# First version of a hand-synchronised four-layer graph network kernel (normalised bilinear attention, masked multi-head attention, GAT, GCN) with resident activations

A Trainium2 kernel in raw Bass, reviewed for correctness before it was run.

## The reference

~~~python
import numpy as np
import jax
import jax.numpy as jnp
def _softmax(x, axis=-1):
    return jax.nn.softmax(x, axis=axis)
def _gelu(x):
    return jax.nn.gelu(x, approximate=True)
def _silu(x):
    return jax.nn.silu(x)
def _sigmoid(x):
    return jax.nn.sigmoid(x)
def _layernorm(x, axis=-1, eps=1e-05):
    m = jnp.mean(x, axis=axis, keepdims=True)
    v = jnp.var(x, axis=axis, keepdims=True)
    return (x - m) / jnp.sqrt(v + eps)
def _scatter_add(tgt, idx, src, axis=0):
    return tgt.at[idx].add(src)
def _segment_sum(src, seg, n):
    return jax.ops.segment_sum(src, seg, n)
kernel_name = 'mk_adj_preln_d4_adj_r2_8a1602'
def setup_inputs(seed: int=0):
    np.random.seed(seed)
    _w = jnp.asarray
    def _rec_inputs():
        import jax
        import jax.numpy as jnp
        _gk = jax.random.key(seed)
        x = 7.22e-05 + 1 * jax.random.normal(jax.random.fold_in(_gk, 1), (64, 128, 256), jnp.float32)
        _a = jax.random.bernoulli(jax.random.fold_in(_gk, 2), 0.0625, (128, 128))
        _af = _a.astype(jnp.float32)
        adj = _af
        return (x, adj)
    x, adj = _rec_inputs()
    def _L0_gnn_setup():
        import jax, jax.numpy as jnp
        import numpy as np
        B, N, D = (8, 1024, 256)
        key = jax.random.key(seed)
        k1, k2, k3, k4, k5 = jax.random.split(key, 5)
        neuron_states = jax.random.normal(k1, (B, N, D), dtype=jnp.float32)
        adjacency = jax.random.randint(k2, (N, N), 0, 2).astype(jnp.float32)
        scale = 1.0 / np.sqrt(D)
        Wq = jax.random.normal(k3, (D, D), dtype=jnp.float32) * scale
        Wk = jax.random.normal(k4, (D, D), dtype=jnp.float32) * scale
        Wv = jax.random.normal(k5, (D, D), dtype=jnp.float32) * scale
        return {'neuron_states': neuron_states, 'adjacency': adjacency, 'Wq': Wq, 'Wk': Wk, 'Wv': Wv}
    _L0_gnn_all = _L0_gnn_setup()
    _L0_gnn_in = {k: v for k, v in _L0_gnn_all.items() if k in ('Wq', 'Wk', 'Wv')}
    del _L0_gnn_all
    def _L1_gnn_setup():
        import jax, jax.numpy as jnp
        import numpy as np
        B, N, D, H = (4, 1024, 256, 8)
        HD = D // H
        key = jax.random.key(seed)
        ks = jax.random.split(key, 10)
        x = jax.random.normal(ks[0], (B, N, D), dtype=jnp.float32)
        adj = (jax.random.uniform(ks[1], (N, N)) < 0.1).astype(jnp.float32)
        s = 1.0 / np.sqrt(D)
        Wq = jax.random.normal(ks[2], (D, D), dtype=jnp.float32) * s
        Wk = jax.random.normal(ks[3], (D, D), dtype=jnp.float32) * s
        Wv = jax.random.normal(ks[4], (D, D), dtype=jnp.float32) * s
        Wo = jax.random.normal(ks[5], (D, D), dtype=jnp.float32) * s
        bq = jnp.zeros((D,), jnp.float32)
        bk = jnp.zeros((D,), jnp.float32)
        bv = jnp.zeros((D,), jnp.float32)
        bo = jnp.zeros((D,), jnp.float32)
        return {'x': x, 'adj': adj, 'Wq': Wq, 'bq': bq, 'Wk': Wk, 'bk': bk, 'Wv': Wv, 'bv': bv, 'Wo': Wo, 'bo': bo}
    _L1_gnn_all = _L1_gnn_setup()
    _L1_gnn_in = {k: v for k, v in _L1_gnn_all.items() if k in ('Wq', 'bq', 'Wk', 'bk', 'Wv', 'bv', 'Wo', 'bo')}
    del _L1_gnn_all
    def _L2_gnn_setup():
        import jax, jax.numpy as jnp
        import numpy as np
        ALPHA = 0.2
        key = jax.random.key(seed)
        k0, k1, k2, k3 = jax.random.split(key, 4)
        B, N, C, F = (64, 512, 256, 256)
        x = jax.random.normal(k0, (B, N, C), dtype=jnp.float32)
        W = jax.random.normal(k1, (C, F), dtype=jnp.float32) * (1.414 / np.sqrt(C + F))
        a = jax.random.normal(k2, (2 * F, 1), dtype=jnp.float32) * (1.414 / np.sqrt(2 * F + 1))
        beta = jnp.ones((1,), dtype=jnp.float32)
        mask = (jax.random.uniform(k3, (N, N)) < 0.3).astype(jnp.float32)
        return {'x': x, 'W': W, 'a': a, 'beta': beta, 'mask': mask}
    _L2_gnn_all = _L2_gnn_setup()
    _L2_gnn_in = {k: v for k, v in _L2_gnn_all.items() if k in ('W', 'a', 'beta')}
    del _L2_gnn_all
    def _L3_gnn_setup():
        import jax, jax.numpy as jnp
        import numpy as np
        B, N, F_IN, F_OUT = (16, 1024, 256, 256)
        key = jax.random.key(seed)
        k1, k2, k3 = jax.random.split(key, 3)
        x = jax.random.normal(k1, (B, N, F_IN), dtype=jnp.float32)
        adj = jax.random.uniform(k2, (N, N), dtype=jnp.float32)
        bound = np.sqrt(6.0 / F_OUT)
        weight = jax.random.uniform(k3, (F_IN, F_OUT), dtype=jnp.float32, minval=-bound, maxval=bound)
        bias = jnp.zeros((F_OUT,), dtype=jnp.float32)
        return {'x': x, 'adj': adj, 'weight': weight, 'bias': bias}
    _L3_gnn_all = _L3_gnn_setup()
    _L3_gnn_in = {k: v for k, v in _L3_gnn_all.items() if k in ('weight', 'bias')}
    del _L3_gnn_all
    return {'x': x, 'adj': adj, 'L0_gnn_Wq': _L0_gnn_in['Wq'], 'L0_gnn_Wk': _L0_gnn_in['Wk'], 'L0_gnn_Wv': _L0_gnn_in['Wv'], 'L1_gnn_Wq': _L1_gnn_in['Wq'], 'L1_gnn_bq': _L1_gnn_in['bq'], 'L1_gnn_Wk': _L1_gnn_in['Wk'], 'L1_gnn_bk': _L1_gnn_in['bk'], 'L1_gnn_Wv': _L1_gnn_in['Wv'], 'L1_gnn_bv': _L1_gnn_in['bv'], 'L1_gnn_Wo': _L1_gnn_in['Wo'], 'L1_gnn_bo': _L1_gnn_in['bo'], 'L2_gnn_W': _L2_gnn_in['W'], 'L2_gnn_a': _L2_gnn_in['a'], 'L2_gnn_beta': _L2_gnn_in['beta'], 'L3_gnn_weight': _L3_gnn_in['weight'], 'L3_gnn_bias': _L3_gnn_in['bias']}
def reference(x, adj, L0_gnn_Wq, L0_gnn_Wk, L0_gnn_Wv, L1_gnn_Wq, L1_gnn_bq, L1_gnn_Wk, L1_gnn_bk, L1_gnn_Wv, L1_gnn_bv, L1_gnn_Wo, L1_gnn_bo, L2_gnn_W, L2_gnn_a, L2_gnn_beta, L3_gnn_weight, L3_gnn_bias):
    import jax
    import jax.numpy as jnp
    def _L0_gnn_ref(neuron_states, adjacency, Wq, Wk, Wv):
        import jax, jax.numpy as jnp
        import numpy as np
        B, N, D = (8, 1024, 256)
        q = jnp.einsum('bnd,ed->bne', neuron_states, Wq)
        k = jnp.einsum('bnd,ed->bne', neuron_states, Wk)
        v = jnp.einsum('bnd,ed->bne', neuron_states, Wv)
        rel = jnp.einsum('bnd,bmd->bnm', q, k)
        rel = adjacency.T[None, :, :] * rel
        rel = rel / jnp.linalg.norm(rel, axis=2, keepdims=True)
        return jnp.einsum('bnm,bmd->bnd', rel, v)
    def _L1_gnn_ref(x, adj, Wq, bq, Wk, bk, Wv, bv, Wo, bo):
        import jax, jax.numpy as jnp
        import numpy as np
        B, N, D, H = (4, 1024, 256, 8)
        HD = D // H
        b, n, d = x.shape
        q = (x @ Wq + bq).reshape(b, n, H, HD)
        k = (x @ Wk + bk).reshape(b, n, H, HD)
        v = (x @ Wv + bv).reshape(b, n, H, HD)
        scores = jnp.einsum('bqhd,bkhd->bhqk', q, k) / jnp.sqrt(jnp.float32(HD))
        scores = scores + (1.0 - adj)[None, None, :, :] * -1000000000.0
        attn = jax.nn.softmax(scores, axis=-1)
        out = jnp.einsum('bhqk,bkhd->bqhd', attn, v).reshape(b, n, d)
        return out @ Wo + bo
    def _L2_gnn_ref(x, W, a, beta, mask):
        import jax, jax.numpy as jnp
        import numpy as np
        ALPHA = 0.2
        F_ = W.shape[1]
        h = jnp.einsum('bnc,cf->bnf', x, W)
        a1, a2 = (a[:F_, 0], a[F_:, 0])
        s1 = jnp.einsum('bnf,f->bn', h, a1)
        s2 = jnp.einsum('bnf,f->bn', h, a2)
        e = jax.nn.leaky_relu(s1[:, :, None] + s2[:, None, :], negative_slope=ALPHA)
        e = e * mask[None, :, :]
        att = jax.nn.softmax(e, axis=2)
        h_prime = jnp.einsum('bij,bjf->bif', att, h)
        return jax.nn.elu(h_prime + beta * h)
    def _L3_gnn_ref(x, adj, weight, bias):
        import jax, jax.numpy as jnp
        import numpy as np
        B, N, F_IN, F_OUT = (16, 1024, 256, 256)
        deg = adj.sum(axis=1)
        deg_inv_sqrt = jnp.where(deg > 0, jax.lax.rsqrt(deg), 0.0)
        norm_adj = adj * deg_inv_sqrt[:, None] * deg_inv_sqrt[None, :]
        support = jnp.einsum('bni,io->bno', x, weight)
        output = jnp.einsum('nm,bmo->bno', norm_adj, support)
        return output + bias
    h = jnp.maximum(_layernorm(x, axis=-1), 0.0)
    x = x + _L0_gnn_ref(h, adj, L0_gnn_Wq, L0_gnn_Wk, L0_gnn_Wv)
    h = jnp.maximum(_layernorm(x, axis=-1), 0.0)
    x = x + _L1_gnn_ref(h, adj, L1_gnn_Wq, L1_gnn_bq, L1_gnn_Wk, L1_gnn_bk, L1_gnn_Wv, L1_gnn_bv, L1_gnn_Wo, L1_gnn_bo)
    h = jnp.maximum(_layernorm(x, axis=-1), 0.0)
    x = x + _L2_gnn_ref(h, L2_gnn_W, L2_gnn_a, L2_gnn_beta, adj)
    h = jnp.maximum(_layernorm(x, axis=-1), 0.0)
    x = x + _L3_gnn_ref(h, adj, L3_gnn_weight, L3_gnn_bias)
    return x
_drawn_inputs = setup_inputs
def setup_inputs(seed=0):
    import zlib
    import numpy as np
    out = dict(_drawn_inputs(seed))
    spreads = {'L1_gnn_bq': (0.0, 0.8),
     'L1_gnn_bk': (0.0, 0.8),
     'L1_gnn_bv': (0.0, 0.1),
     'L1_gnn_bo': (0.0, 0.1),
     'L3_gnn_bias': (0.0, 0.1)}
    factors = {'L2_gnn_a': 8.0}
    for name, (base, spread) in spreads.items():
        noise = np.random.default_rng([zlib.crc32(name.encode()), seed]).standard_normal(out[name].shape)
        drawn = base * np.exp(spread * noise) if base else spread * noise
        out[name] = jnp.asarray(drawn.astype(out[name].dtype))
    for name, factor in factors.items():
        out[name] = (out[name] * factor).astype(out[name].dtype)
    return out
~~~

## The kernel

A first version; none has passed the check yet.

The kernel keeps all 64 graphs in SBUF (`xs`) and runs four pre-norm residual layers over them in 16 groups of four, with the five engines ordered only by explicit semaphores. It folds weights where algebra allows: `Wq^T Wk` into one matrix, `bv` through `Wo` into the output bias, the attention vectors into `W`, `beta` onto the diagonal of the attention matrix, and ELU's -1 into the last bias. Wide projections use float32r operands split into hi and lo parts, with three product terms to recover fp32 accuracy. Each layer prepares the next group's layer norm while the current group is still in the matmul and softmax stages.

~~~python
from contextlib import ExitStack
import concourse.bass as bass
from concourse import mybir
ALU = mybir.AluOpType
ACT = mybir.ActivationFunctionType
F32 = mybir.dt.float32
F32R = mybir.dt.float32r
AX_X = mybir.AxisListType.X
def four_layer_graph_kernel(nc, x, adj, L0_gnn_Wq, L0_gnn_Wk, L0_gnn_Wv,
                            L1_gnn_Wq, L1_gnn_bq, L1_gnn_Wk, L1_gnn_bk, L1_gnn_Wv, L1_gnn_bv,
                            L1_gnn_Wo, L1_gnn_bo, L2_gnn_W, L2_gnn_a, L2_gnn_beta,
                            L3_gnn_weight, L3_gnn_bias, out):
    B, N, D = x.shape
    P = 128
    GB = 4
    G = B // GB
    C = D // P
    GN = GB * N
    GD = GB * D
    H = 8
    HD = D // H
    R = P // HD
    PB = 2
    NP = B // PB
    EPS = 1e-05
    ALPHA = 0.2
    BIG = 1000000000.0
    TINY = 1e-30
    assert N == P and GN == 512 and C == 2 and R == 4
    ctx = ExitStack()
    with ctx:
        def sb(name, shape, dt=F32):
            return ctx.enter_context(nc.sbuf_tensor(name, shape, dt))
        def sem(name):
            return ctx.enter_context(nc.semaphore(name))
        ps = ctx.enter_context(nc.psum_tensor("ps", [P, 8, 512], F32))
        xs = sb("xs", [P, B * D])
        adj_n = sb("adj_n", [P, N])
        ident = sb("ident", [P, P])
        ones = sb("ones", [P, P])
        maskb = sb("maskb", [P, N])
        beta_i = sb("beta_i", [P, N])
        beta_c = sb("beta_c", [P, 1])
        deg = sb("deg", [P, 1])
        deg_pos = sb("deg_pos", [P, 1])
        deg_safe = sb("deg_safe", [P, 1])
        deg_pow = sb("deg_pow", [P, 1])
        dis = sb("dis", [P, 1])
        adj_s = sb("adj_s", [P, N])
        norm_adj_t = sb("norm_adj_t", [P, N])
        expo = sb("expo", [P, 8])
        eps_c = sb("eps_c", [P, GB])
        bo_row = sb("bo_row", [P, D])
        b3_row = sb("b3_row", [P, D])
        bq_c = sb("bq_c", [P, C])
        bqs_c = sb("bqs_c", [P, C])
        bk_c = sb("bk_c", [P, C])
        bv_c = sb("bv_c", [P, C])
        bv_rep = sb("bv_rep", [P, C, P])
        a_row = sb("a_row", [P, 2, D])
        wq0 = sb("wq0", [P, C, D])
        wk0 = sb("wk0", [P, C, D])
        wv0 = sb("wv0", [P, C, D])
        wstage = sb("wstage", [P, 4, C, D])
        w_o = sb("w_o", [P, C, D])
        w2x = sb("w2x", [P, C, D + 2])
        w2c = sb("w2c", [P, C, 2])
        w2junk = sb("w2junk", [P, D])
        w2rep = sb("w2rep", [P, C, P])
        m_hi, m_lo = sb("m_hi", [P, C, D], F32R), sb("m_lo", [P, C, D], F32R)
        v0_hi, v0_lo = sb("v0_hi", [P, C, D], F32R), sb("v0_lo", [P, C, D], F32R)
        q1_hi, q1_lo = sb("q1_hi", [P, C, D], F32R), sb("q1_lo", [P, C, D], F32R)
        k1_hi, k1_lo = sb("k1_hi", [P, C, D], F32R), sb("k1_lo", [P, C, D], F32R)
        v1_hi, v1_lo = sb("v1_hi", [P, C, D], F32R), sb("v1_lo", [P, C, D], F32R)
        w3_hi, w3_lo = sb("w3_hi", [P, C, D], F32R), sb("w3_lo", [P, C, D], F32R)
        w2_hi, w2_lo = sb("w2_hi", [P, C, D + 2], F32R), sb("w2_lo", [P, C, D + 2], F32R)
        s2_hi, s2_lo = sb("s2_hi", [P, C, P], F32R), sb("s2_lo", [P, C, P], F32R)
        st = sb("st", [P, GB, 6])
        st_seen = sb("st_seen", [P, 1])
        mv = sb("mv", [P, GB, 2])
        veps = sb("veps", [P, GB])
        rstd = sb("rstd", [P, GB])
        nmr = sb("nmr", [P, GB])
        xn = sb("xn", [P, GB, D])
        h_t = sb("h_t", [P, C, GN])
        h_hi = sb("h_hi", [P, C, GN], F32R)
        h_lo = sb("h_lo", [P, C, GN], F32R)
        buf_a = sb("buf_a", [P, C, GN])
        buf_b = sb("buf_b", [P, C, GN])
        vals = sb("vals", [P, 2, GB, D])
        rel = sb("rel", [P, GN])
        rel2 = sb("rel2", [P, GN])
        nrm = sb("nrm", [P, GB])
        rnrm = sb("rnrm", [P, GB])
        sc = sb("sc", [P, PB, R, C, N])
        mx = sb("mx", [P, PB, R * C])
        pr = sb("pr", [P, 2, PB, R, C, N])
        sums = sb("sums", [P, PB, C, R])
        rinv = sb("rinv", [P, PB, C, R])
        rinv_x = sb("rinv_x", [P, PB, C, P])
        rinv_t = sb("rinv_t", [P, C, PB * N])
        pr_t = sb("pr_t", [P, 2, R, N])
        o_t = sb("o_t", [P, C, PB * N])
        s1 = sb("s1", [P, GB])
        e2 = sb("e2", [P, GB, N])
        p2 = sb("p2", [P, GB, N])
        p2_t = sb("p2_t", [P, GB, N])
        mx2 = sb("mx2", [P, GB])
        sum2 = sb("sum2", [P, GB])
        ri2 = sb("ri2", [P, GB])
        a_hi = sb("a_hi", [P, 2, C, GN], F32R)
        a_lo = (h_hi, h_lo)
        sems = {}
        def S(name):
            if name not in sems:
                sems[name] = sem(name)
            return sems[name]
        w_in, x_in, x_out = S("w_in"), S("x_in"), S("x_out")
        su_pool, su_dve, su_pe, su_act = S("su_pool"), S("su_dve"), S("su_pe"), S("su_act")
        bn_done, stat_ready, veps_done, rstd_ready, nmr_ready = S("bn_done"), S("stat_ready"), S("veps_done"), S("rstd_ready"), S("nmr_ready")
        xn_ready, turned, ht_ready, hi_ready, lo_ready = S("xn_ready"), S("turned"), S("ht_ready"), S("hi_ready"), S("lo_ready")
        def xg(g, b=0, nb=GB):
            return xs[:, bass.ds(g * GD + b * D, nb * D)]
        def bc(ap, reps):
            return ap.unsqueeze(1).broadcast_to([P, reps, N])
        def bcol(ap, cols):
            return ap.unsqueeze(2).broadcast_to([P, ap.shape[1], cols])
        def f32(ap):
            return ap.bitcast(F32)
        weights = [L1_gnn_Wq, L1_gnn_Wk, L1_gnn_Wv, L3_gnn_weight]
        loads = [(adj_n[:], adj)]
        loads += [(t[:], w.rearrange("(c p) f -> p c f", p=P))
                  for t, w in ((wq0, L0_gnn_Wq), (wk0, L0_gnn_Wk), (wv0, L0_gnn_Wv), (w_o, L1_gnn_Wo))]
        loads += [(wstage[:, i], w.rearrange("(c p) f -> p c f", p=P)) for i, w in enumerate(weights)]
        loads += [(w2x[:, :, 0:D], L2_gnn_W.rearrange("(c p) f -> p c f", p=P))]
        loads += [(a_row[:], L2_gnn_a.rearrange("(t f) o -> (o t) f", t=2).partition_broadcast(P))]
        loads += [(t[:], v.partition_broadcast(P)) for t, v in
                  ((bo_row, L1_gnn_bo), (b3_row, L3_gnn_bias), (beta_c, L2_gnn_beta))]
        loads += [(t[:], v.rearrange("(c p) -> p c", p=P)) for t, v in
                  ((bq_c, L1_gnn_bq), (bk_c, L1_gnn_bk), (bv_c, L1_gnn_bv))]
        NLOAD = len(loads)
        block = ctx.enter_context(nc.Block())
        @block.sync
        def _(sp):
            with nc.allow_non_contiguous_dma(reason="bias columns"):
                for dst, src in loads[:4]:
                    sp.dma_start(dst, src).then_inc(w_in, 16)
                for g in range(2):
                    sp.dma_start(xg(g).rearrange("p (b d) -> p b d", b=GB),
                                 x[g * GB:(g + 1) * GB].rearrange("b n d -> n b d")).then_inc(x_in, 16)
                    sp.wait_ge(x_in, 16 * (g + 1))
                for dst, src in loads[4:]:
                    sp.dma_start(dst, src).then_inc(w_in, 16)
            with sp.Fori(2, G) as g:
                sp.wait_ge(x_in, g * 16)
                sp.dma_start(xg(g).rearrange("p (b d) -> p b d", b=GB),
                             x[bass.ds(g * GB, GB)].rearrange("b n d -> n b d")).then_inc(x_in, 16)
            with sp.Fori(0, G) as g:
                sp.wait_ge(S("fin3"), g + 1)
                sp.dma_start(out[bass.ds(g * GB, GB)].rearrange("b n d -> n b d"),
                             xg(g).rearrange("p (b d) -> p b d", b=GB)).then_inc(x_out, 16)
            sp.wait_ge(x_out, 16 * G)
        @block.tensor
        def _(pe):
            def split3(o, lhs, rhs, which, first=True, last=True):
                terms = {"hi": [(0, 0), (0, 1)], "lo": [(1, 0)], "all": [(0, 0), (0, 1), (1, 0)]}[which]
                steps = [(a, b, c) for a, b in terms for c in range(C)]
                for i, (a, b, c) in enumerate(steps):
                    m = pe.matmul(o, lhs[a](c), rhs[b](c), start=first and i == 0,
                                  stop=last and i == len(steps) - 1, skip_group_check=True)
                return m
            def proj_t(bank, w_hi, w_lo, which):
                for f in range(C):
                    for a, hb in (("hi", h_hi), ("lo", h_lo)):
                        if a != which:
                            continue
                        ws = (w_hi, w_lo) if a == "hi" else (w_hi,)
                        for wi, w in enumerate(ws):
                            for c in range(C):
                                m = pe.matmul(ps[:, bank + f, :], w[:, c, f * P:(f + 1) * P], hb[:, c, :],
                                              start=(a == "hi" and wi == 0 and c == 0),
                                              stop=(a == "lo" and c == C - 1), skip_group_check=True)
                return m
            def proj_n(o, b, w_hi, w_lo):
                cols = slice(b * N, (b + 1) * N)
                return split3(o, (lambda c: h_hi[:, c, cols], lambda c: h_lo[:, c, cols]),
                              (lambda c: w_hi[:, c, :], lambda c: w_lo[:, c, :]), "all")
            def turn(n, bank):
                pe.wait_ge(xn_ready, n + 1)
                for c in range(C):
                    for b in range(GB):
                        m = pe.transpose(ps[:, bank + c, b * N:(b + 1) * N], xn[:, b, c * P:(c + 1) * P], ident[:])
                m.then_inc(turned, 1)
            pe.wait_ge(w_in, 16 * NLOAD)
            pe.wait_ge(su_pool, 1)
            for dc in range(C):
                for ec in range(C):
                    m = pe.matmul(ps[:, dc, 0:D], wq0[:, ec, dc * P:(dc + 1) * P], wk0[:, ec, :],
                                  start=(ec == 0), stop=(ec == C - 1))
            for dc in range(C):
                for ec in range(C):
                    m = pe.transpose(ps[:, 2 + dc, ec * P:(ec + 1) * P], wv0[:, ec, dc * P:(dc + 1) * P], ident[:])
            m.then_inc(su_pe, 1)
            pe.wait_ge(su_dve, 1)
            pe.transpose(ps[:, 4, 0:N], adj_s[:], ident[:])
            for c in range(C):
                m = pe.matmul(ps[:, 7, 0:D], bv_rep[:, c, :], w_o[:, c, :], start=(c == 0), stop=(c == C - 1))
            m.then_inc(su_pe, 1)
            turn(0, 5)
            pe.wait_ge(su_dve, 2)
            def l0(g):
                pe.wait_ge(hi_ready, g + 1)
                proj_t(0, m_hi, m_lo, "hi")
                pe.wait_ge(lo_ready, g + 1)
                proj_t(0, m_hi, m_lo, "lo").then_inc(S("g_done"), 1)
                pe.wait_ge(S("fin0"), g)
                for b in range(GB):
                    m = proj_n(ps[:, 2 + b // 2, (b % 2) * D:(b % 2 + 1) * D], b, v0_hi, v0_lo)
                m.then_inc(S("v_done"), 1)
                pe.wait_ge(S("gt_ready"), g + 1)
                for b in range(GB):
                    for c in range(C):
                        m = pe.matmul(ps[:, 4, b * N:(b + 1) * N], h_t[:, c, b * N:(b + 1) * N],
                                      buf_a[:, c, b * N:(b + 1) * N], start=(c == 0), stop=(c == C - 1))
                m.then_inc(S("rel_done"), 1)
                turn(g + 1, 5)
                pe.wait_ge(S("rel_ready"), g + 1)
                pe.wait_ge(S("v_ready"), g + 1)
                for b in range(GB):
                    m = pe.matmul(ps[:, 2 + b // 2, (b % 2) * D:(b % 2 + 1) * D], rel[:, b * N:(b + 1) * N],
                                  vals[:, 0, b, :], start=True, stop=True)
                m.then_inc(S("out0_done"), 1)
                pe.wait_ge(S("rel2_ready"), g + 1)
                for b in range(GB):
                    m = pe.matmul(ps[:, 7, b:b + 1], rel2[:, b * N:(b + 1) * N], ones[:, 0:1], start=True, stop=True)
                m.then_inc(S("nrm_done"), 1)
            with pe.Fori(0, G - 1) as g:
                l0(g)
            l0(G - 1)
            def qk(g, first):
                pe.wait_ge(hi_ready, g + G + 1)
                proj_t(4, q1_hi, q1_lo, "hi")
                if not first:
                    pe.wait_ge(S("fin1"), 2 * g - 1)
                proj_t(6, k1_hi, k1_lo, "hi")
                pe.wait_ge(lo_ready, g + G + 1)
                proj_t(4, q1_hi, q1_lo, "lo").then_inc(S("q_done"), 1)
                proj_t(6, k1_hi, k1_lo, "lo").then_inc(S("k_done"), 1)
            def scores(g, half):
                p = 2 * g + half
                for b2 in range(PB):
                    cols = slice((2 * half + b2) * N, (2 * half + b2 + 1) * N)
                    for f in range(C):
                        for r in range(R):
                            rows = slice(r * HD, (r + 1) * HD)
                            o = b2 * C * N + f * N
                            m = pe.matmul(ps[:, r, o:o + N], buf_a[rows, f, cols], buf_b[rows, f, cols],
                                          start=True, stop=True)
                m.then_inc(S("s_done"), 1)
            def scores_wait(g, half):
                pe.wait_ge(S("q_ready"), g + 1)
                pe.wait_ge(S("k_ready"), g + 1)
                pe.wait_ge(S("masked"), 4 * g + 2 * half)
            def attend(g, half, p):
                def turn_p(j):
                    b2, f = divmod(j, C)
                    if j >= 2:
                        pe.wait_ge(S("pt_ready"), 4 * p + j - 1)
                    for r in range(R):
                        m = pe.transpose(ps[:, 4 + f, r * N:(r + 1) * N], pr[:, half, b2, r, f, :], ident[:])
                    m.then_inc(S("pt_done"), 1)
                def apply_p(j):
                    b2, f = divmod(j, C)
                    pe.wait_ge(S("pt_ready"), 4 * p + j + 1)
                    o = f * PB * N + b2 * N
                    for r in range(R):
                        v_cols = slice(f * P + r * HD, f * P + (r + 1) * HD)
                        m = pe.matmul(ps[r * HD:(r + 1) * HD, 6, o:o + N], vals[:, 0, 2 * half + b2, v_cols],
                                      pr_t[:, j % 2, r, :], start=True, stop=True)
                    return m
                pe.wait_ge(S("fin1"), p)
                pe.wait_ge(S("spread"), p + 1)
                for b2 in range(PB):
                    for f in range(C):
                        o = f * PB * N + b2 * N
                        m = pe.transpose(ps[:, 7, o:o + N], rinv_x[:, b2, f, :], ident[:])
                m.then_inc(S("rt_done"), 1)
                turn_p(0)
                turn_p(1)
                apply_p(0)
                turn_p(2)
                apply_p(1)
                turn_p(3)
                apply_p(2)
                apply_p(3).then_inc(S("pv_done"), 1)
                pe.wait_ge(S("o_ready"), p + 1)
                for b2 in range(PB):
                    for f in range(C):
                        m = pe.matmul(ps[:, 7, b2 * D:(b2 + 1) * D], o_t[:, f, b2 * N:(b2 + 1) * N], w_o[:, f, :],
                                      start=(f == 0), stop=(f == C - 1))
                m.then_inc(S("y_done"), 1)
            def l1(g, first):
                qk(g, first)
                scores_wait(g, 0)
                scores(g, 0)
                if not first:
                    attend(g, 1, 2 * g - 1)
                for b in range(GB):
                    m = proj_n(ps[:, 4 + b // 2, (b % 2) * D:(b % 2 + 1) * D], b, v1_hi, v1_lo)
                m.then_inc(S("v1_done"), 1)
                scores_wait(g, 1)
                scores(g, 1)
                pe.wait_ge(S("v1_ready"), g + 1)
                turn(g + G + 1, 4)
                pe.wait_ge(ht_ready, g + G + 2)
                attend(g, 0, 2 * g)
            pe.wait_ge(S("nrm_ready"), G)
            pe.wait_ge(S("fin0"), G)
            l1(0, True)
            with pe.Fori(1, G - 1) as g:
                l1(g, False)
            l1(G - 1, False)
            attend(G, 1, NP - 1)
            def sum_rows(g):
                pe.wait_ge(hi_ready, g + 2 * G + 1)
                pe.wait_ge(S("e_ready"), g)
                for w in (s2_hi, s2_lo):
                    for c in range(C):
                        pe.matmul(ps[:, 4, :], w[:, c, :], h_hi[:, c, :], start=(w is s2_hi and c == 0), stop=False,
                                  skip_group_check=True)
                pe.wait_ge(lo_ready, g + 2 * G + 1)
                for c in range(C):
                    m = pe.matmul(ps[:, 4, :], s2_hi[:, c, :], h_lo[:, c, :], start=False, stop=(c == C - 1),
                                  skip_group_check=True)
                m.then_inc(S("s2_done"), 1)
            def project2(g, first):
                pe.wait_ge(S("h_ready"), g)
                if not first:
                    pe.wait_ge(S("fin2"), g - 1)
                for b in (2, 3, 0, 1):
                    m = proj_n(ps[:, b, 0:D + 2], b, w2_hi, w2_lo)
                m.then_inc(S("h_done"), 1)
            def turn_p2(g):
                pe.wait_ge(S("p2_ready"), g)
                for b in range(GB):
                    m = pe.transpose(ps[:, 7, b * N:(b + 1) * N], p2[:, b, :], ident[:])
                m.then_inc(S("p2_turned"), 1)
            def attend2(g, slot, last):
                pe.wait_ge(S("p2t_ready"), g)
                pe.wait_ge(S("h_ready"), g if last else g + 1)
                for b in range(GB):
                    m = pe.matmul(ps[:, b // 2, (b % 2) * D:(b % 2 + 1) * D], p2_t[:, b, :], vals[:, slot, b, :],
                                  start=True, stop=True)
                m.then_inc(S("att_done"), 1)
            def l2(g, slot, first, last):
                sum_rows(g)
                project2(g, first)
                if not first:
                    turn_p2(g)
                if not last:
                    turn(g + 2 * G + 1, 5)
                if not first:
                    attend2(g, 1 - slot, False)
            pe.wait_ge(S("fin1"), NP)
            l2(0, 0, True, False)
            with pe.Fori(0, (G - 2) // 2) as i:
                l2(2 * i + 1, 1, False, False)
                l2(2 * i + 2, 0, False, False)
            l2(G - 1, 1, False, True)
            turn_p2(G)
            attend2(G, 1, True)
            def gather(g):
                pe.wait_ge(S("hn_ready"), g + 1)
                pe.wait_ge(S("a_lo_ready"), g)
                for b in range(GB):
                    for c in range(C):
                        m = pe.matmul(ps[:, c, b * N:(b + 1) * N],
                                      buf_a[:, :, :].rearrange("p c (b d) -> p (c b) d", d=D)[:, b, c * P:(c + 1) * P],
                                      norm_adj_t[:], start=True, stop=True)
                m.then_inc(S("a_done"), 1)
            def project3(g, slot):
                pe.wait_ge(S("a_lo_ready"), g + 1)
                pe.wait_ge(S("fin3"), g)
                for b in range(GB):
                    cols = slice(b * N, (b + 1) * N)
                    m = split3(ps[:, 2 + b // 2, (b % 2) * D:(b % 2 + 1) * D],
                               (lambda c: a_hi[:, slot, c, cols], lambda c: a_lo[slot][:, c, cols]),
                               (lambda c: w3_hi[:, c, :], lambda c: w3_lo[:, c, :]), "all")
                m.then_inc(S("out3_done"), 1)
            pe.wait_ge(S("fin2"), G)
            gather(0)
            with pe.Fori(0, (G - 2) // 2) as i:
                for k in range(2):
                    gather(2 * i + k + 1)
                    project3(2 * i + k, k)
            gather(G - 1)
            project3(G - 2, 0)
            project3(G - 1, 1)
        @block.vector
        def _(dve):
            def stats(n, g, ready, count):
                dve.wait_ge(ready, count)
                for b in range(GB):
                    i = dve.bn_stats(st[:, b, :], xg(g, b, 1))
                i.then_inc(bn_done, 1)
                dve.wait_ge(bn_done, n + 1)
                dve.tensor_copy(st_seen[:], st[:, 0, 0:1])
                for b in range(GB):
                    i = dve.bn_aggr(mv[:, b, :], st[:, b, :])
                i.then_inc(stat_ready, 1)
            def shift(n):
                dve.wait_ge(rstd_ready, n + 1)
                dve.scalar_tensor_tensor(nmr[:], mv[:, :, 0], -1.0, rstd[:], ALU.mult, ALU.mult).then_inc(nmr_ready, 1)
            def normalise(n, g):
                shift(n)
                dve.wait_ge(nmr_ready, n + 1)
                dve.wait_ge(turned, n)
                for b in range(GB):
                    i = dve.tensor_scalar(xn[:, b, :], xg(g, b, 1), rstd[:, b:b + 1], nmr[:, b:b + 1],
                                          ALU.mult, ALU.add)
                i.then_inc(xn_ready, 1)
            def hi_part(n):
                dve.wait_ge(ht_ready, n + 1)
                dve.tensor_copy(h_hi[:], h_t[:]).then_inc(hi_ready, 1)
            dve.wait_ge(w_in, 16 * NLOAD)
            dve.wait_ge(su_pool, 1)
            stats(0, 0, x_in, 16)
            own = [0]
            def mine(i):
                own[0] += 1
                i.then_inc(S("su_own"), 1)
                dve.wait_ge(S("su_own"), own[0])
            dve.tensor_reduce(deg[:], adj_n[:], AX_X, ALU.add).then_inc(S("deg_ready"), 1)
            normalise(0, 0)
            dve.tensor_scalar(maskb[:], adj_n[:], -1.0, BIG, ALU.add, ALU.mult)
            dve.tensor_scalar(beta_i[:], ident[:], beta_c[:, 0:1], None, ALU.mult)
            dve.tensor_scalar(b3_row[:], b3_row[:], -1.0, None, ALU.add)
            dve.tensor_scalar(bqs_c[:], bq_c[:], float(HD) ** -0.5, None, ALU.mult)
            for c in range(C):
                dve.tensor_scalar(bv_rep[:, c, :], ones[:], bv_c[:, c:c + 1], None, ALU.mult)
            dve.wait_ge(S("dis_ready"), 1)
            mine(dve.tensor_scalar(deg_pos[:], deg[:], 0.0, None, ALU.is_gt))
            mine(dve.tensor_tensor(dis[:], deg_pow[:], deg_pos[:], ALU.mult))
            dve.tensor_scalar(adj_s[:], adj_n[:], dis[:, 0:1], None, ALU.mult).then_inc(su_dve, 1)
            def split(hi, lo, src):
                mine(dve.tensor_copy(hi, src))
                dve.tensor_tensor(lo, src, f32(hi), ALU.subtract)
            hi_part(0)
            dve.wait_ge(su_pe, 1)
            split(m_hi[:], m_lo[:], ps[:, 0:2, 0:D])
            split(v0_hi[:], v0_lo[:], ps[:, 2:4, 0:D])
            for i, (hi, lo) in enumerate(((q1_hi, q1_lo), (k1_hi, k1_lo), (v1_hi, v1_lo), (w3_hi, w3_lo))):
                split(hi[:], lo[:], wstage[:, i])
            for c in range(C):
                for t in range(2):
                    mine(dve.tensor_tensor(w2junk[:], w2x[:, c, 0:D], a_row[:, t, :], ALU.mult))
                    mine(dve.tensor_reduce(w2c[:, c, t:t + 1], w2junk[:], AX_X, ALU.add))
            for c in range(C):
                dve.tensor_copy(w2x[:, c, D:D + 2], w2c[:, c, 0:1].broadcast_to([P, 2]))
                mine(dve.tensor_scalar(w2rep[:, c, :], ones[:], w2c[:, c, 1:2], None, ALU.mult))
            split(w2_hi[:], w2_lo[:], w2x[:])
            split(s2_hi[:], s2_lo[:], w2rep[:])
            dve.wait_ge(su_pe, 2)
            dve.tensor_scalar(norm_adj_t[:], ps[:, 4, 0:N], dis[:, 0:1], None, ALU.mult)
            dve.tensor_tensor(bo_row[:], ps[:, 7, 0:D], bo_row[:], ALU.add).then_inc(su_dve, 1)
            def l0(g, stats_args):
                stats(g + 1, *stats_args)
                normalise(g + 1, stats_args[0])
                dve.wait_ge(S("rel_done"), g + 1)
                dve.tensor_tensor(rel[:].rearrange("p (b n) -> p b n", b=GB),
                                  ps[:, 4, :].rearrange("p (b n) -> p b n", b=GB),
                                  bc(adj_n[:], GB), ALU.mult).then_inc(S("rel_ready"), 1)
                hi_part(g + 1)
                dve.wait_ge(S("nrm_done"), g + 1)
                dve.tensor_copy(nrm[:], ps[:, 7, 0:GB]).then_inc(S("nrm_ready"), 1)
                dve.wait_ge(S("out0_done"), g + 1)
                dve.wait_ge(S("rnrm_ready"), g + 1)
                for b in range(GB):
                    i = dve.scalar_tensor_tensor(xg(g, b, 1), ps[:, 2 + b // 2, (b % 2) * D:(b % 2 + 1) * D],
                                                 rnrm[:, b:b + 1], xg(g, b, 1), ALU.mult, ALU.add)
                i.then_inc(S("fin0"), 1)
            with dve.Fori(0, G - 1) as g:
                l0(g, (g + 1, x_in, g * 16 + 32))
            l0(G - 1, (0, S("fin0"), 1))
            def mask_max(g, half):
                p = 2 * g + half
                dve.wait_ge(S("s_done"), p + 1)
                for b2 in range(PB):
                    if not (isinstance(g, int) and 2 * p + b2 < 2):
                        dve.wait_ge(S("shifted"), 2 * p + b2 - 1)
                    for f in range(C):
                        o = b2 * C * N + f * N
                        i = dve.tensor_tensor(sc[:, b2, :, f, :], ps[:, 0:R, o:o + N], bc(maskb[:], R), ALU.add)
                    i.then_inc(S("masked"), 1)
                    dve.wait_ge(S("masked"), 2 * p + b2 + 1)
                    dve.tensor_reduce(mx[:, b2, :], sc[:, b2].rearrange("p r f n -> p (r f) n"), AX_X,
                                      ALU.max).then_inc(S("max_ready"), 1)
            def sum_probs(p, half):
                for b2 in range(PB):
                    dve.wait_ge(S("exp_ready"), 2 * p + b2 + 1)
                    i = dve.tensor_reduce(sums[:, b2], pr[:, half, b2].rearrange("p r f n -> p f r n"), AX_X, ALU.add)
                i.then_inc(S("sums_own"), 1)
                dve.wait_ge(S("sums_own"), p + 1)
                dve.wait_ge(S("spread"), p)
                dve.reciprocal(rinv[:].rearrange("p b f r -> p (b f r)"),
                               sums[:].rearrange("p b f r -> p (b f r)")).then_inc(S("rinv_ready"), 1)
            def weigh(p):
                dve.wait_ge(S("pv_done"), p + 1)
                dve.wait_ge(S("rt_ready"), p + 1)
                dve.tensor_tensor(o_t[:].rearrange("p c n -> p (c n)"), ps[:, 6, :],
                                  rinv_t[:].rearrange("p c n -> p (c n)"), ALU.mult).then_inc(S("o_ready"), 1)
            def add1(g, half, p):
                dve.wait_ge(S("y_done"), p + 1)
                dve.wait_ge(S("bias1"), g + 1)
                dve.tensor_tensor(xg(g, PB * half, PB), ps[:, 7, :], xg(g, PB * half, PB), ALU.add)\
                   .then_inc(S("fin1"), 1)
            def l1(g, first, stats_args):
                if not first:
                    sum_probs(2 * g - 1, 1)
                mask_max(g, 0)
                if not first:
                    weigh(2 * g - 1)
                    add1(g - 1, 1, 2 * g - 1)
                stats(g + G + 1, *stats_args)
                normalise(g + G + 1, stats_args[0])
                sum_probs(2 * g, 0)
                mask_max(g, 1)
                hi_part(g + G + 1)
                weigh(2 * g)
                add1(g, 0, 2 * g)
            l1(0, True, (1, S("fin0"), G))
            with dve.Fori(1, G - 1) as g:
                l1(g, False, (g + 1, S("fin0"), G))
            l1(G - 1, False, (0, S("fin1"), 2))
            sum_probs(NP - 1, 1)
            weigh(NP - 1)
            add1(G - 1, 1, NP - 1)
            def edges(g):
                dve.wait_ge(S("s2_done"), g + 1)
                dve.wait_ge(S("s1_ready"), g + 1)
                dve.wait_ge(S("shifted2"), g)
                dve.tensor_tensor(e2[:], ps[:, 4, :].rearrange("p (b n) -> p b n", b=GB), bcol(s1[:], N),
                                  ALU.add).then_inc(S("e_ready"), 1)
                dve.wait_ge(S("e_ready"), g + 1)
                dve.scalar_tensor_tensor(e2[:], e2[:], ALPHA, e2[:], ALU.mult, ALU.max).then_inc(S("lr_own"), 1)
                dve.wait_ge(S("lr_own"), g + 1)
                dve.tensor_tensor(e2[:], e2[:], bc(adj_n[:], GB), ALU.mult).then_inc(S("em_own"), 1)
                dve.wait_ge(S("em_own"), g + 1)
                dve.tensor_reduce(mx2[:], e2[:], AX_X, ALU.max).then_inc(S("max2_ready"), 1)
            def sum_probs2(g):
                dve.wait_ge(S("exp2_ready"), g + 1)
                dve.tensor_reduce(sum2[:], p2[:], AX_X, ALU.add).then_inc(S("sum2_own"), 1)
                dve.wait_ge(S("sum2_own"), g + 1)
                dve.reciprocal(ri2[:], sum2[:]).then_inc(S("ri2_ready"), 1)
            def add_beta(g):
                dve.wait_ge(S("p2_turned"), g)
                dve.tensor_tensor(p2_t[:], ps[:, 7, :].rearrange("p (b n) -> p b n", b=GB), bc(beta_i[:], GB),
                                  ALU.add).then_inc(S("p2t_ready"), 1)
            def add2(g):
                dve.wait_ge(S("ey_ready"), g)
                dve.scalar_tensor_tensor(xg(g - 1), ps[:, 0:2, :].rearrange("p a n -> p (a n)"), 0.0, xg(g - 1),
                                         ALU.max, ALU.add).then_inc(S("r_own"), 1)
                dve.wait_ge(S("r_own"), g)
                dve.scalar_tensor_tensor(xg(g - 1), buf_b[:].rearrange("p c n -> p (c n)"), 1.0, xg(g - 1),
                                         ALU.min, ALU.add).then_inc(S("fin2"), 1)
            def l2(g, first, stats_args):
                stats(g + 2 * G + 1, *stats_args)
                if not (isinstance(g, int) and g == G - 1):
                    normalise(g + 2 * G + 1, stats_args[0])
                else:
                    shift(g + 2 * G + 1)
                if not first:
                    add_beta(g)
                edges(g)
                if not (isinstance(g, int) and g == G - 1):
                    hi_part(g + 2 * G + 1)
                if not first:
                    add2(g)
                sum_probs2(g)
            l2(0, True, (1, S("fin1"), NP))
            with dve.Fori(1, G - 1) as g:
                l2(g, False, (g + 1, S("fin1"), NP))
            l2(G - 1, False, (0, S("fin2"), 1))
            add_beta(G)
            add2(G)
            def lo3(g, slot):
                dve.wait_ge(S("a_hi_ready"), g + 1)
                dve.tensor_tensor(a_lo[slot][:], ps[:, 0:2, :], f32(a_hi[:, slot]), ALU.subtract)\
                   .then_inc(S("a_lo_ready"), 1)
            def add3(g):
                dve.wait_ge(S("out3_done"), g + 1)
                dve.wait_ge(S("bias3"), g + 1)
                dve.tensor_tensor(xg(g), ps[:, 2:4, :].rearrange("p a n -> p (a n)"), xg(g), ALU.add)\
                   .then_inc(S("fin3"), 1)
            def stage3(g):
                stats(g + 3 * G, g, S("fin2"), G)
                dve.wait_ge(S("hn_ready"), g)
                shift(g + 3 * G)
            stage3(1)
            lo3(0, 0)
            with dve.Fori(0, (G - 2) // 2) as i:
                for k in range(2):
                    stage3(2 * i + k + 2)
                    lo3(2 * i + k + 1, 1 - k)
                    add3(2 * i + k)
            lo3(G - 1, 1)
            add3(G - 2)
            add3(G - 1)
        @block.scalar
        def _(act):
            def h_part(n, bank):
                act.wait_ge(turned, n + 1)
                act.activation(h_t[:], ps[:, bank:bank + 2, :], ACT.Relu).then_inc(ht_ready, 1)
            h_part(0, 5)
            def l0(g):
                act.wait_ge(S("g_done"), g + 1)
                act.activation(buf_a[:], ps[:, 0:2, :], ACT.Copy).then_inc(S("gt_ready"), 1)
                act.wait_ge(S("v_done"), g + 1)
                act.activation(vals[:, 0].rearrange("p b d -> p (b d)"),
                               ps[:, 2:4, :].rearrange("p a n -> p (a n)"), ACT.Copy).then_inc(S("v_ready"), 1)
                h_part(g + 1, 5)
            with act.Fori(0, G) as g:
                l0(g)
            def take_turned(p):
                act.wait_ge(S("rinv_ready"), p + 1)
                act.wait_ge(S("rt_done"), p)
                act.activation(rinv_x[:].rearrange("p b f (r d) -> p (b f r) d", d=HD),
                               rinv[:].rearrange("p b f r -> p (b f r)").unsqueeze(2).broadcast_to([P, PB * C * R, HD]),
                               ACT.Copy).then_inc(S("spread"), 1)
                act.wait_ge(S("rt_done"), p + 1)
                act.activation(rinv_t[:].rearrange("p c n -> p (c n)"), ps[:, 7, :], ACT.Copy)\
                   .then_inc(S("rt_ready"), 1)
                for j in range(PB * C):
                    act.wait_ge(S("pt_done"), 4 * p + j + 1)
                    act.activation(pr_t[:, j % 2].rearrange("p r n -> p (r n)"), ps[:, 4 + j % C, :], ACT.Copy)\
                       .then_inc(S("pt_ready"), 1)
            def exponent(p, half, b2):
                act.wait_ge(S("shifted"), 2 * p + b2 + 1)
                t = pr[:, half, b2].rearrange("p r f n -> p (r f n)")
                act.activation(t, t, ACT.Exp).then_inc(S("exp_ready"), 1)
            def l1(g, first):
                act.wait_ge(S("q_done"), g + 1)
                for f in range(C):
                    i = act.activation(buf_a[:, f, :], ps[:, 4 + f, :], ACT.Identity, bias=bqs_c[:, f:f + 1],
                                       scale=float(HD) ** -0.5)
                i.then_inc(S("q_ready"), 1)
                act.wait_ge(S("k_done"), g + 1)
                for f in range(C):
                    i = act.activation(buf_b[:, f, :], ps[:, 6 + f, :], ACT.Identity, bias=bk_c[:, f:f + 1])
                i.then_inc(S("k_ready"), 1)
                if not first:
                    take_turned(2 * g - 1)
                exponent(2 * g, 0, 0)
                act.wait_ge(S("v1_done"), g + 1)
                act.activation(vals[:, 0].rearrange("p b d -> p (b d)"),
                               ps[:, 4:6, :].rearrange("p a n -> p (a n)"), ACT.Copy).then_inc(S("v1_ready"), 1)
                exponent(2 * g, 0, 1)
                h_part(g + G + 1, 4)
                take_turned(2 * g)
                exponent(2 * g + 1, 1, 0)
                exponent(2 * g + 1, 1, 1)
            act.wait_ge(su_dve, 2)
            l1(0, True)
            with act.Fori(1, G) as g:
                l1(g, False)
            take_turned(NP - 1)
            def take_h(g, slot):
                act.wait_ge(S("h_done"), g + 1)
                act.wait_ge(S("e_ready"), g)
                act.activation(s1[:], ps[:, 0:GB, D], ACT.Copy).then_inc(S("s1_ready"), 1)
                act.activation(vals[:, slot], ps[:, 0:GB, 0:D], ACT.Copy).then_inc(S("h_ready"), 1)
            def exponent2(g):
                act.wait_ge(S("shifted2"), g + 1)
                act.activation(p2[:], p2[:], ACT.Exp).then_inc(S("exp2_ready"), 1)
            def exp_y(g):
                act.wait_ge(S("att_done"), g)
                act.activation(buf_b[:], ps[:, 0:2, :], ACT.Exp).then_inc(S("ey_ready"), 1)
            def natural(g):
                act.wait_ge(nmr_ready, g + 3 * G + 1)
                act.wait_ge(S("a_done"), g)
                for b in range(GB):
                    i = act.activation(buf_a[:].rearrange("p c (b d) -> p (c b) d", d=D)[:, b, :], xg(g, b, 1),
                                       ACT.Relu, bias=nmr[:, b:b + 1], scale=rstd[:, b:b + 1])
                i.then_inc(S("hn_ready"), 1)
            def l2(g, slot, first):
                take_h(g, slot)
                if not (isinstance(g, int) and g == G - 1):
                    h_part(g + 2 * G + 1, 5)
                if not first:
                    exp_y(g)
                exponent2(g)
            act.wait_ge(S("fin1"), NP)
            l2(0, 0, True)
            with act.Fori(0, (G - 2) // 2) as i:
                l2(2 * i + 1, 1, False)
                l2(2 * i + 2, 0, False)
            l2(G - 1, 1, False)
            natural(0)
            exp_y(G)
            def hi3(g, slot):
                act.wait_ge(S("a_done"), g + 1)
                act.activation(a_hi[:, slot], ps[:, 0:2, :], ACT.Copy).then_inc(S("a_hi_ready"), 1)
            hi3(0, 0)
            natural(1)
            with act.Fori(0, (G - 2) // 2) as i:
                for k in range(2):
                    hi3(2 * i + k + 1, 1 - k)
                    natural(2 * i + k + 2)
            hi3(G - 1, 1)
        @block.gpsimd
        def _(pool):
            def minus_half(n_cols):
                return expo[:, 0:n_cols]
            def rstd_part(n):
                pool.wait_ge(stat_ready, n + 1)
                pool.tensor_tensor(veps[:], mv[:, :, 1], eps_c[:], ALU.add).then_inc(veps_done, 1)
                pool.wait_ge(veps_done, n + 1)
                pool.tensor_tensor(rstd[:], veps[:], minus_half(GB), ALU.pow).then_inc(rstd_ready, 1)
            def lo_part(n):
                pool.wait_ge(hi_ready, n + 1)
                pool.tensor_tensor(h_lo[:], h_t[:], f32(h_hi[:]), ALU.subtract).then_inc(lo_ready, 1)
            pool.memset(ones[:], 1.0)
            pool.memset(expo[:], -0.5)
            pool.memset(eps_c[:], EPS)
            pool.memset(ident[:], 0.0).then_inc(S("su_zero"), 1)
            pool.wait_ge(S("su_zero"), 1)
            pool.affine_select(out=ident[:], in_=ident[:], compare_op=ALU.not_equal, fill=1.0, base=0,
                               pattern=[[-1, P]], channel_multiplier=1).then_inc(su_pool, 1)
            pool.wait_ge(su_pool, 1)
            rstd_part(0)
            pool.wait_ge(S("deg_ready"), 1)
            pool.tensor_scalar(deg_safe[:], deg[:], TINY, None, ALU.max).then_inc(S("dis_own"), 1)
            pool.wait_ge(S("dis_own"), 1)
            pool.tensor_tensor(deg_pow[:], deg_safe[:], minus_half(1), ALU.pow).then_inc(S("dis_ready"), 1)
            lo_part(0)
            with pool.Fori(0, G) as g:
                rstd_part(g + 1)
                pool.wait_ge(S("rel_ready"), g + 1)
                pool.tensor_tensor(rel2[:], rel[:], rel[:], ALU.mult).then_inc(S("rel2_ready"), 1)
                pool.wait_ge(S("nrm_ready"), g + 1)
                pool.tensor_tensor(rnrm[:], nrm[:], minus_half(GB), ALU.pow).then_inc(S("rnrm_ready"), 1)
                lo_part(g + 1)
            pool.wait_ge(su_dve, 2)
            def shift_scores(g, half):
                p = 2 * g + half
                for b2 in range(PB):
                    pool.wait_ge(S("max_ready"), 2 * p + b2 + 1)
                    if not (isinstance(g, int) and p < 2):
                        pool.wait_ge(S("fin1"), p - 1)
                    pool.tensor_tensor(pr[:, half, b2].rearrange("p r f n -> p (r f) n"),
                                       sc[:, b2].rearrange("p r f n -> p (r f) n"), bcol(mx[:, b2, :], N),
                                       ALU.subtract).then_inc(S("shifted"), 1)
            def l1(g):
                shift_scores(g, 0)
                rstd_part(g + G + 1)
                pool.wait_ge(xn_ready, g + G + 1)
                pool.wait_ge(S("fin0"), g + 1)
                pool.tensor_tensor(xg(g).rearrange("p (b d) -> p b d", b=GB), xg(g).rearrange("p (b d) -> p b d", b=GB),
                                   bo_row[:].unsqueeze(1).broadcast_to([P, GB, D]), ALU.add).then_inc(S("bias1"), 1)
                shift_scores(g, 1)
                lo_part(g + G + 1)
            l1(0)
            with pool.Fori(1, G) as g:
                l1(g)
            def l2(g):
                rstd_part(g + 2 * G + 1)
                pool.wait_ge(S("max2_ready"), g + 1)
                pool.wait_ge(S("p2_turned"), g)
                pool.tensor_tensor(p2[:], e2[:], bcol(mx2[:], N), ALU.subtract).then_inc(S("shifted2"), 1)
                if not (isinstance(g, int) and g == G - 1):
                    lo_part(g + 2 * G + 1)
                pool.wait_ge(S("ri2_ready"), g + 1)
                pool.tensor_tensor(p2[:], p2[:], bcol(ri2[:], N), ALU.mult).then_inc(S("p2_ready"), 1)
            with pool.Fori(0, G - 1) as g:
                l2(g)
            l2(G - 1)
            def bias3(g):
                pool.wait_ge(S("hn_ready"), g + 1)
                pool.tensor_tensor(xg(g).rearrange("p (b d) -> p b d", b=GB), xg(g).rearrange("p (b d) -> p b d", b=GB),
                                   b3_row[:].unsqueeze(1).broadcast_to([P, GB, D]), ALU.add).then_inc(S("bias3"), 1)
            pool.wait_ge(S("hn_ready"), 1)
            rstd_part(3 * G + 1)
            bias3(0)
            with pool.Fori(2, G) as g:
                pool.wait_ge(S("hn_ready"), g)
                rstd_part(g + 3 * G)
                bias3(g - 1)
            bias3(G - 1)
_INS = ['x', 'adj', 'L0_gnn_Wq', 'L0_gnn_Wk', 'L0_gnn_Wv', 'L1_gnn_Wq', 'L1_gnn_bq', 'L1_gnn_Wk', 'L1_gnn_bk',
        'L1_gnn_Wv', 'L1_gnn_bv', 'L1_gnn_Wo', 'L1_gnn_bo', 'L2_gnn_W', 'L2_gnn_a', 'L2_gnn_beta',
        'L3_gnn_weight', 'L3_gnn_bias']
_OUTS = [((64, 128, 256), 'float32')]
def kernel(**inputs):
    import numpy as _np
    import concourse.bacc as _bacc
    from concourse import mybir as _mybir
    from concourse.bass_utils import run_bass_kernel_spmd as _run
    nc = _bacc.Bacc("TRN2", target_bir_lowering=False, num_devices=1)
    arrays, args = {}, []
    for name in _INS:
        a = _np.ascontiguousarray(inputs[name])
        arrays[f"in_{name}_dram"] = a
        args.append(nc.dram_tensor(f"in_{name}_dram", a.shape, _mybir.dt.from_np(a.dtype), kind="ExternalInput").ap())
    for i, (shape, dtype) in enumerate(_OUTS):
        dt = _mybir.dt.from_np(_np.dtype(dtype))
        args.append(nc.dram_tensor(f"out_{i}_dram", shape, dt, kind="ExternalOutput").ap())
    four_layer_graph_kernel(nc, *args)
    r = _run(nc, [arrays], core_ids=[0])
    got = tuple(r.results[0][f"out_{i}_dram"] for i in range(len(_OUTS)))
    return got[0]
~~~

## The check

The check is the build for the chip, then a run in the instruction-level simulator with its race detector on. The run must end, and the outputs must be finite and agree with the reference within bounds. The ways it can end:

A. it passes
B. a data race: two accesses to the same memory (SBUF, PSUM or DRAM) that nothing orders, a PSUM bank conflict among them
C. a semaphore race: a wait that different increments can meet, or an increment or clear that is not ordered with a wait and can change what the wait sees
D. deadlock or hang: instructions wait on each other for ever, whether the build finds the cycle, the simulator stops, or the run times out
E. NaN or inf turns up in an output or on the way
F. wrong values: finite, but they differ from the reference by more than the check allows
G. a read of memory that was never written or still holds another tile's data, or an access out of bounds
H. the build refuses the kernel: no space, an operand or instruction that the hardware rules do not allow, or a check of the builder such as low-precision accumulation
I. the chip stops the program with an error

## The review, before the run

**Space.** The large SBUF tensors sum to 211,504 bytes per partition and the small ones to 588, giving 212,092. The Trainium skill's page "SBUF — State Buffer" leaves about 208 KiB, or 212,992 bytes. Rounding every tensor up to 32 bytes gives 212,608, so 384 bytes remain for any builder constants. It fits, but a 64-byte rounding would not. PSUM is exactly full with `[P, 8, 512]`.

**Layer 0.**
- Banks 0-1 are freed by `gt_ready`, and banks 2-3 by `v_ready` and `pe.wait_ge(S("fin0"), g)`. Bank 4 is freed by `rel_ready`, and banks 5-6 through `hi_ready`.
- Bank 7 has no direct wait, but `fin0 >= g` follows the `nrm` copy in vector order.
- `h_t` is rewritten only after `turned`, which tensor issues after the `rel` matmuls and after both `hi_ready` and `lo_ready`.

**Layer 1.**
- `masked` rises by 4 per group, so `4 * g + 2 * half` frees banks 0-3 exactly.
- `sc` reuse waits for `shifted >= 2p+b2-1`, the previous pair's read of the same slot. `pr` reuse waits for `fin1 >= p-1`, which means pair p-2 is finished.
- `pr_t[:, j % 2]` is rewritten after `pt_done` of turn j, which follows `apply_p(j-2)`.
- `rinv_t` is protected because the turn of `rinv_x` follows `fin1 >= p`.
- `vals` still holds group g-1 in `attend(g, 1, 2 * g - 1)`, since the V projection comes later.

**Layer 2.**
- Banks 0-1 carry both h and the attended result. `project2` waits for `fin2 >= g-1`, and `attend2` waits for `h_ready >= g+1`.
- The last `attend2` has no `fin2` wait. It is covered because `p2t_ready` G comes from `add_beta(G)`, after `add2(G-1)` on vector.

**Layer 3.**
- `gather(g)` waits for `a_lo_ready >= g`, and `project3` waits for `fin3 >= g`.
- `nmr` and `rstd` are rewritten only after `hn_ready`.
- The two `a_lo` slots are safe because `gather(g)` follows `project3(g-2)`.

**Counts.**
- `stats` and `rstd_part` both cover n = 0 to 63. `turn`, `h_part`, `hi_part` and `lo_part` all cover 0 to 47.
- There are 17 weight loads on `w_in`, waited for only as a total. The `x_in` loads are serialised by `sp`, so no partial count can meet a wait.
- Walking groups 0, 1 and 15 of each layer found no cycle.
- Same-engine reads after writes go through semaphores such as `bn_done`, `su_own`, `sums_own`, `lr_own`, `em_own` and `r_own`.

**PSUM accumulation.** The open hi/lo groups sit alone in their banks between `start` and `stop`. The four row tiles of `scores` write four different banks. The column tiles of `apply_p` write different quadrants of bank 6. Both match the Trainium skill's page "PSUM — Partial Sum Buffer". The column-tiled matmuls use plain fp32 rather than float32r.

**Mathematics.**
- The layer 0 product is produced as [m, n], so multiplying by `adj_n` is the transposed mask, and the norm is summed over partitions as required.
- The head layout f*4+r agrees between `scores`, `rinv_x` and `w_o`.
- ELU's missing -1 is a constant per row, which layer norm removes. `b3_row` restores it at the end.
- `deg` of zero gives 1e15 times 0, which is finite. Masked exponents go to 0.
- No read of unwritten memory was found. `s1` reads column D, which the 258-column projection writes.

**Doubtful.** What remains is builder acceptance:
- operands starting at partition 96 without an explicit tile position;
- float32r outputs from GpSimd in `lo_part`;
- the grouping `"(t f) o -> (o t) f"` over a size-one axis;
- about 83 semaphores.

None of these contradicts a stated rule. The place that deserves the least trust is the SBUF budget together with these operand forms.

Chances: A 54%, B 8%, C 3%, D 4%, E 2%, F 9%, G 2%, H 17%, I 1%.

Forecast: A.

## The result

The version passed the check.

## Why

The version passed, and the run shown is that single pass. What follows explains it by reading. Every broken variant mentioned is not run.

**Layer 2, banks 0-1.** These banks hold the projected h of one group and then the attended result of the previous group.
- Tensor may overwrite h only after scalar has copied it out. `pe.wait_ge(S("h_ready"), g if last else g + 1)` ensures that.
- For every call but the last, dropping it would leave only `p2t_ready`. That comes from `add_beta(g)`, which does not depend on `take_h(g)`, so the matmuls would race with the copy.
- In the other direction, `project2` has `pe.wait_ge(S("fin2"), g - 1)`. `hi_ready`, `lo_ready`, `e_ready` and `h_ready` can all be met before `exp_y(g-1)` and `add2(g-1)` finish reading, so this wait is the one that orders them.

**Layer 2, `vals`.** The two slots are needed because `attend2` for group g-1 runs after `take_h(g)`. With one slot it would multiply by the wrong group's h. Slot reuse is safe because `take_h(g)` waits for `h_done`, and `project2(g)` follows the `attend2` of group g-2 in tensor order.

**Layer 1, banks 0-3.** `masked` rises by two per pair, so `pe.wait_ge(S("masked"), 4 * g + 2 * half)` asks for every earlier pair.
- For g of 1 and above, the second half is also covered: `attend(g, 1, 2 * g - 1)` waits for `o_ready`, which vector raises after `mask_max(g, 0)`.
- In group 0 no `attend` stands between the two score blocks. A wait for only `4 * g` there would let the second block overwrite scores still being masked.

**Layer 1, banks 4-7.** `proj_t(6, ...)` waits for `fin1 >= 2g-1`, which means pair 2g-2 has been added out of bank 7. The transpose of `rinv_x` then waits for `spread`. Scalar raises that after it has read the K projection from banks 6-7.

**Loads.** Group g+1 of `x` is load number g+2, and vector waits for `g * 16 + 32`, exactly that many increments. Each load is issued only after the earlier ones have completed, so increments of two loads cannot mix to meet one wait. `w_in` is waited for only at its total.

**Layer 3.** `gather(g)` comes after `project3(g-2)` in tensor order, so `hi3(g, slot)` cannot overwrite an `a_hi` slot still in use. `stage3` holds `nmr` back with `dve.wait_ge(S("hn_ready"), g)`, and the gpsimd loop holds `rstd` back the same way.

**Accumulation.** Where two graphs share a bank in `proj_n`, the first group is finished before the second starts. The groups that stay open between the hi and lo terms each have a bank to themselves.

**Values.** `min(exp(y), 1) + max(y, 0)` is ELU plus one. The extra one is constant along each row, so layer norm removes it, and `b3_row` minus one restores the output. A constant left uncancelled on the residual `xs` would have shown as a uniform offset in the output.

**Space.** The tensors sum to 212,092 bytes per partition. The build accepted them along with the 83 semaphores, the operands at partition 96 and the float32r outputs on gpsimd.

The evidence does not give the margin of error against the bounds or the SBUF bytes left over. It does not show which waits are redundant, nor whether the three-term float32r split was needed.

## On a chip

The page "ScalarE: Activation LUTs" reports `exp` off by up to 165 ULP on trn2, so the two softmaxes and the ELU may differ slightly from the reference's. How a chip rounds the float32r copies and evaluates `ALU.pow` on gpsimd is shown by nothing here. The run order on real engines rests on the semaphores in the code and on each engine's program order, in which the race detector reported no fault.

## The review in hindsight

The forecast was right. The deciding step was going bank by bank through PSUM and pairing each reuse with a wait or an engine's program order. An example is the last `attend2`, which has no `fin2` wait and was traced through `add_beta(G)` and `add2(G-1)`. The space sum agrees with a recount of the declared tensors, including the 32-byte rounding.

There are real gaps. The review passes over the layer 2 slots of `vals`, the reuse of `buf_b`, `p2` and `p2_t`, and bank 7 there. All are closed by code, `vals` by `h_done`, `p2` by `p2_turned`, but the review does not say so. "Walking groups 0, 1 and 15 of each layer found no cycle" reports a result without the walk, so a reader cannot check it. Numerics got little attention: the accuracy of the split and of `pow` was not weighed, although F was given 9%.

The largest doubt, 17% on the build's refusal, rested on the tight SBUF budget, the semaphore count and operand forms that no stated rule forbids. The build settled it in the kernel's favour.

## What to carry to other kernels

In a hand-synchronised kernel, take each reused bank or buffer and name the last reader on each engine and the wait that holds back the next writer. Where no direct wait exists, look for a chain of waits that passes through another engine's program order. Program order alone does not cover a read after a write on the same Vector engine. Check the first and last trips separately, because work that orders the steady state may be missing there, as the `attend` between the two score blocks is in layer 1's first group. When all on-chip space is planned by hand, add up every tensor per partition with its padding before judging the rest.
